# A change to a kernel

A Trainium2 kernel in raw Bass. Each change is traced through the code before it is run; then its result is given, and at the end why.

## The inputs

From the reference program:

~~~python
kernel_name = 'mk_vit_tower_d1_tok_img768_r4_7be031'
~~~

The reference program's inputs, by name, type and shape:

~~~text
x: float32 [8, 3, 128, 128]
L0_tok_W: float32 [192, 768]
L0_tok_b: float32 [192]
L0_attn_wq: float32 [192, 192]
L0_attn_bq: float32 [192]
L0_attn_wk: float32 [192, 192]
L0_attn_bk: float32 [192]
L0_attn_wv: float32 [192, 192]
L0_attn_bv: float32 [192]
L0_attn_wo: float32 [192, 192]
L0_attn_bo: float32 [192]
L0_ffn_phi: float32 [192, 32, 32]
L0_ffn_scale: float32 [1]
L0_ffn_w1: float32 [32, 192, 768]
L0_ffn_b1: float32 [32, 768]
L0_ffn_w2: float32 [32, 768, 192]
L0_ffn_b2: float32 [32, 192]
~~~

## The kernel

This version passes the check below. Parts that the changes do not touch are left out, as marked.

~~~python
import concourse.bass as bass
from concourse import mybir
from contextlib import ExitStack
F32 = mybir.dt.float32
F32R = mybir.dt.float32r
ALU = mybir.AluOpType
ACT = mybir.ActivationFunctionType
AX = mybir.AxisListType
P = 128
B, L, D = 8, 64, 192
DC = D - P
NT = B * L // P
PK = 6
E, S, H = 32, 32, 768
HT = H // P
ROWS = S * B
EG = 4
NG = E // EG
GC = EG * S
EO_IN = 2 * 16
LN_EPS = 1e-5
# ... lines 22 to 27 stand in the diff
KC, QC, VC, OC = 0, D1, 2 * D1, 3 * D1
PT = E * S // P
W1 = H + H // 2
W2 = HT * D
C_PAIRS = ((0, 2), (1, 4), (3, 5))
BANK_FIRST = (0, 2, 4)
ALL, OWN, REST = slice(0, EG * S), slice(0, S), slice(S, EG * S)
FIRST_SLOTS = (((1, ALL), (0, OWN), (2, OWN), (3, OWN)), ((0, REST), (2, REST), (3, REST)))
MORE = len(FIRST_SLOTS[1])
def vit_block(nc, xT, wtokT, tokbias, wattnA, wattnC, phi, scale, b2, wts, out):
    out_v = out.rearrange("b l d -> (b l) d").rearrange("(t p) d -> p t d", p=P)
    ctx = ExitStack()
    with ctx:
        def sb(name, shape, dt=F32):
            return ctx.enter_context(nc.sbuf_tensor(name, shape, dt))
        def sem(name):
            return ctx.enter_context(nc.semaphore(name))
        raw = sb("raw", [P, EG, W1 + W2 + HT])
# ... lines 46 to 48 left out
        xABh = sb("xABh", [P, EG, ROWS], F32R)
        xABl = sb("xABl", [P, EG, ROWS], F32R)
        xCh = sb("xCh", [P, EG, ROWS], F32R)
        xCl = sb("xCl", [P, EG, ROWS], F32R)
        hf = sb("hf", [P, 2 * HT * ROWS])
# ... lines 54 to 68 stand in the diff
        ones = sb("ones", [P, P])
        mhalf = sb("mhalf", [P, E * S // P])
        h = sb("h", [P, NT, D])
        xn = sb("xn", [P, NT, D])
# ... lines 73 to 81 left out
        b2s = sb("b2s", [E, D])
# ... lines 83 to 88 left out
        pss = sb("pss", [P, E * S // P])
        pinv = sb("pinv", [P, E * S // P])
        phs = sb("phs", [P, E * S // P])
# ... lines 92 to 94 left out
        mE = sb("mE", [P, NT, E])
        nM = sb("nM", [P, NT])
        tE = sb("tE", [P, NT, E])
        sE = sb("sE", [P, NT, E])
        rE = sb("rE", [P, NT, E])
        uE = sb("uE", [P, NT, E])
        uS = sb("uS", [P, NT])
        ru = sb("ru", [P, NT])
        xTs = pe_exp[:, 0:3, :].rearrange("p a n -> p (a n)").rearrange("p (t k n) -> p t k n", t=NT, k=PK)
# ... lines 104 to 108 left out
        eog_last, cwT_last = phT, xT2[:, 0, :]
        prob = cws
        probT = cwT
        R = ctx.enter_context(nc.psum_tensor("R", [P, 6, 512], F32))
        EO = R[:, 4:6, :]
        Y = ctx.enter_context(nc.psum_tensor("Y", [P, 2, 512], F32))
        G = 3
        SLOT_BANKS = (0, 1, 2, 5)
        wtok_in, bias_in, attn_in, phi_in, scl_in, b2_in = (
            sem(n) for n in ("wtok_in", "bias_in", "attn_in", "phi_in", "scl_in", "b2_in"))
        tok_in = [sem(f"tok_in{t}") for t in range(NT)]
        w1_in = [sem(f"w1_in{s}") for s in range(EG)]
        w2_in = [sem(f"w2_in{s}") for s in range(EG)]
        eo_in = [sem(f"eo_in{s}") for s in range(EG)]
        out_done = sem("out_done")
        const_up, id_up = sem("const_up"), sem("id_up")
        tok_mm, ve_up, rstd_up, xn1_up = (sem(n) for n in ("tok_mm", "ve_up", "rstd_up", "xn1_up"))
        ones_up, gqk_mm, gvo_mm, gqk_up, gvo_up = (sem(n) for n in ("ones_up", "gqk_mm", "gvo_mm", "gqk_up", "gvo_up"))
        t1_mm, x1T_up, k_mm, v_mm, k_up, v_up = (sem(n) for n in ("t1_mm", "x1T_up", "k_mm", "v_mm", "k_up", "v_up"))
        sc_mm, nmx_up, exp_up, pT_mm, pT_up = (sem(n) for n in ("sc_mm", "nmx_up", "exp_up", "pT_mm", "pT_up"))
        o_mm, pw_up, pwr_up = (sem(n) for n in ("o_mm", "pw_up", "pwr_up"))
        xn2_up, t2_mm, xnT_up, xnp_up, fin_up = (sem(n) for n in ("xn2_up", "t2_mm", "xnT_up", "xnp_up", "fin_up"))
        phsq_up, phss_up, pinv_up, phs_up, phin_up, phT_mm, phh_up, phl_up, xnh_up = (
# ... lines 132 to 139 stand in the diff
        f1_bank, gelu_bank, h_hi, h_hi1, h_lo = (sem(n) for n in ("f1_bank", "gelu_bank", "h_hi", "h_hi1", "h_lo"))
        f2_bank, eo_cp, eo_add = (sem(n) for n in ("f2_bank", "eo_cp", "eo_add"))
        cws_up, cwT_mm, cwT_up, comb = (sem(n) for n in ("cws_up", "cwT_mm", "cwT_up", "comb"))
        dwn_up, half_comb = sem("dwn_up"), sem("half_comb")
        sl_mm, sl_hi, sl_lo = (sem(n) for n in ("sl_mm", "sl_hi", "sl_lo"))
        block = ctx.enter_context(nc.Block())
# ... lines 146 to 154 stand in the diff
            nc.sync.dma_start(raw[:, slot, 0:W1], wts[bass.ds(e, 1), :, 0:W1]).then_inc(w1_in[slot], 16)
            nc.sync.dma_start(raw[:, slot, W1:], wts[bass.ds(e, 1), :, W1:]).then_inc(w2_in[slot], 16)
        def hidden(par, k):
            at = (par * HT + 2 * k) * ROWS
            return hf[:, at:at + 2 * ROWS].rearrange("p (t r) -> p t r", t=2)
        def first_slot_bank(q):
            return Y[:, q, :] if q < 2 else R[:, 2 + q, :]
        def slot_bank(q, first=False):
            bank = first_slot_bank(q) if first else R[:, SLOT_BANKS[q], :]
            return bank.rearrange("p (b n) -> p n b", b=4)
        def f1_bank_of(u, second, k):
            return R[:, 3 * (u ^ second) + k, :]
        def f2_bank_of(u, second, r):
            return R[:, ((0, 1), (2, 0))[second][r] if u == 0 else 3 + r, :]
# ... lines 169 to 172 left out
        def logit_banks(t):
            return ((Y[:, 0, :], Y[:, 1, :]), (R[:, 0, :], R[:, 1, :]), (R[:, 4, :], R[:, 5, :]), (R[:, 3, :], R[:, 2, :]))[t]
        def turns(*stages):
            order = [(at, stage, t) for stage, times in stages for t, at in enumerate(times)]
            for _, stage, t in sorted(order, key=lambda turn: turn[0]):
                stage(t)
        @block.sync
        def _(sp):
            def tokens_in(t):
                sp.dma_start(xTs[:, t, :, :], xT[t]).then_inc(tok_in[t], 16)
            sp.dma_start(wat[:, :], wattnA).then_inc(attn_in, 16)
            sp.dma_start(watC[:, :], wattnC).then_inc(attn_in, 16)
            sp.dma_start(wtk, wtokT).then_inc(wtok_in, 16)
            tokens_in(0)
            sp.dma_start(rb[:, :], tokbias.partition_broadcast(P)).then_inc(bias_in, 16)
            tokens_in(1)
            sp.dma_start(phT[:, :, :], phi).then_inc(phi_in, 16)
            sp.dma_start(scl[:, :], scale.partition_broadcast(P)).then_inc(scl_in, 16)
            tokens_in(2)
            tokens_in(3)
            for e in range(EG):
                load(e, e)
            sp.dma_start(b2s[:, :], b2).then_inc(b2_in, 16)
            def body(j, first, last):
                for i in range(EG):
                    e = j * EG + i
                    for r in range(2):
                        sp.wait_ge(eo_add, e * 2 + (r + 1))
                        if i == 0 and r == 0 and not last:
                            wait(sp, comb, j)
                        at = S * i + SB * r
                        sp.dma_start((eog_last if last else eog)[at:at + SB, :, :], eot[:, 2 * (i % 2) + r, :]).then_inc(eo_in[i], 16)
                    if not last:
                        sp.wait_ge(w1_lo, e + 1)
                        sp.wait_ge(w2_lo, e + 1)
                        sp.wait_ge(gelu_bank, e * 3 + 3)
# ... lines 209 to 215 stand in the diff
        def _(pool):
            nc.gpsimd.memset(ident[:, :], 0.0).then_inc(id_up, 1)
            nc.gpsimd.memset(ones[:, :], 1.0).then_inc(const_up, 1)
            nc.gpsimd.memset(mhalf[:, :], -0.5).then_inc(const_up, 1)
            pool.wait_ge(id_up, 1)
            nc.gpsimd.affine_select(out=ident[:, :], in_=ident[:, :], compare_op=ALU.not_equal, fill=1.0, base=0,
# ... lines 222 to 224 left out
            def phi_pow(_):
# ... lines 226 to 229 left out
                nc.gpsimd.tensor_tensor(phs[:, :], pinv[:, :], scl[:, 0:1].broadcast_to([P, PT]), ALU.mult).then_inc(phs_up, 1)
            def pow1(t):
# ... lines 232 to 236 left out
            def experts_of(x, j, t):
                return x[:, t, bass.ds(j * EG, EG)].unsqueeze(2).broadcast_to([P, EG, S])
            def weights(dst, j, t, scales):
                return nc.gpsimd.tensor_tensor(
                    dst[:, t, :].rearrange("p (e s) -> p e s", s=S),
                    pe_exp[:, t, bass.ds(j * GC, GC)].rearrange("p (e s) -> p e s", s=S),
                    experts_of(scales, j, t), ALU.mult)
            def w1_first(e):
# ... lines 245 to 249 left out
            def w2_first(e):
                pool.wait_ge(w2_hi, e + 1)
                full = raw[:, e, W1:W1 + W2].rearrange("p (t d) -> p t d", t=HT)
                for k in range(PIECES):
                    t = slice(HT // PIECES * k, HT // PIECES * (k + 1))
# ... lines 255 to 296 stand in the diff
        @block.scalar
        def _(act):
            def phi_squares(half):
                act.wait_ge(phi_in, 16)
# ... lines 301 to 303 left out
            def phi_scale(half):
                act.wait_ge(phs_up, 1)
                for c in range(4 * half, 4 * half + 4):
                    x = nc.scalar.activation(phT[:, c, :], phT[:, c, :], ACT.Copy, scale=phs[:, c:c + 1])
                x.then_inc(phin_up, 1)
            def phi_hi(part):
                for a in range(2):
                    n = slice(512 * a, 512 * a + 512)
                    act.wait_ge(phT_mm, 2 * part + (a + 1))
                    if part == 0:
                        nc.scalar.activation(phAh[:, n], Y[:, a, :], ACT.Copy).then_inc(phh_up, 1)
                    else:
                        nc.scalar.activation(phCs[0:DC, n], Y[0:DC, a, :], ACT.Copy).then_inc(phh_up, 1)
            def spread(t):
                act.wait_ge(xn2_up, t + 1)
                nc.scalar.activation(xnp[:, t, D:], xnp[:, t, P:D], ACT.Copy).then_inc(xnp_up, 1)
            def w1_split(e, par, slot, grp):
                act.wait_ge(w1_in[slot], grp * 16 + 16)
                wait(act, f1_bank, (e - 2) * 3 + 3 if not isinstance(e, int) or e >= 2 else 0)
                nc.scalar.activation(w1h[:, par, :], raw[:, slot, 0:W1], ACT.Copy).then_inc(w1_hi, 1)
            def w2_split(e, par, slot, grp):
                act.wait_ge(w2_in[slot], grp * 16 + 16)
                wait(act, f2_bank, (e - 2) * 2 + 2 if not isinstance(e, int) or e >= 2 else 0)
                nc.scalar.activation(w2s[:, par, :, 0:D],
                                     raw[:, slot, W1:W1 + W2].rearrange("p (t d) -> p t d", t=HT),
                                     ACT.Copy).then_inc(w2_hi, 1)
            def gelu(n, par, slot, grp):
                act.wait_ge(w2_in[slot], grp * 16 + 16)
                wait(act, h_lo, (n - 2) * 3 + 3 if not isinstance(n, int) or n >= 2 else 0)
                for k in range(3):
# ... lines 334 to 340 left out
                    g.then_inc(gelu_bank, 1)
                act.wait_ge(gelu_bank, n * 3 + 2)
                wait(act, f2_bank, (n - 2) * 2 + 2 if not isinstance(n, int) or n >= 2 else 0)
                nc.scalar.activation(hh[:, par, 2:4, :], hidden(par, 1), ACT.Copy).then_inc(h_hi1, 1)
            def slots_hi(jj):
                for q in range(4):
                    x = (xABh, xCh)[q // 2]
                    act.wait_ge(sl_mm, jj * 4 + (q + 1))
                    nc.scalar.activation(images(x, q % 2), slot_bank(q), ACT.Copy).then_inc(sl_hi, 1)
            def slots_hi_first(part):
                for k, (q, n) in enumerate(FIRST_SLOTS[part]):
                    x = (xABh, xCh)[q // 2]
                    act.wait_ge(sl_mm, q + 1)
                    if part:
                        act.wait_ge(sl_lo, k + 2)
                    nc.scalar.activation(images(x, q % 2)[:, n, :], slot_bank(q, True)[:, n, :],
                                         ACT.Copy).then_inc(sl_hi, 1)
            def values(t):
                act.wait_ge(v_mm, t + 1)
                nc.scalar.activation(v[:, t, :], v_bank(t), ACT.Copy).then_inc(v_up, 1)
            def x1T(t):
                act.wait_ge(t1_mm, t + 1)
                nc.scalar.activation(xT2[:, 0, P * t:P * t + P], R[:, t, 2 * P:3 * P], ACT.Copy)
                nc.scalar.activation(xT2[0:DC, 1, P * t:P * t + P], R[0:DC, t, 3 * P:4 * P],
                                     ACT.Copy).then_inc(x1T_up, 1)
            def fold_vo(_):
                act.wait_ge(gvo_mm, 1)
                nc.scalar.activation(gvo[:, 0, :], EO[:, 0, 0:D], ACT.Copy)
                nc.scalar.activation(gvo[0:DC1, 1, :], EO[0:DC1, 1, 0:D], ACT.Copy).then_inc(gvo_up, 1)
            def keys(t):
# ... lines 371 to 373 left out
                nc.scalar.activation(kC[:, c], R[0:DC1, t, P:2 * P], ACT.Copy).then_inc(k_up, 1)
# ... lines 375 to 383 left out
            def pT(t):
                act.wait_ge(pT_mm, t + 1)
                nc.scalar.activation(probT[:, P * t:P * t + P], R[:, t, P:2 * P], ACT.Copy).then_inc(pT_up, 1)
            def xnT(t):
                act.wait_ge(t2_mm, t + 1)
                nc.scalar.activation(xABh[:, t, :], R[:, t, 2 * P:4 * P], ACT.Copy).then_inc(xnh_up, 1)
            def near_exp(t):
                act.wait_ge(lgm_up, t + 1)
                nc.scalar.activation(pe_exp[:, t, 0:GC], pe_exp[:, t, 0:GC], ACT.Exp).then_inc(lge_up, 1)
            def far_copy(step):
# ... lines 394 to 398 left out
                n = slice(512, 1024) if half else slice(GC, 512)
                nc.scalar.activation(pe_exp[:, t, n], logit_banks(t)[half][:, n.start - 512 * half:], ACT.Copy).then_inc(far_cp, 1)
            def far_exps(t):
                act.wait_ge(far_sub, t + 1)
                nc.scalar.activation(pe_exp[:, t, GC:], pe_exp[:, t, GC:], ACT.Exp).then_inc(far_exp, 1)
            def expert_max(t):
                act.wait_ge(nM_up, t + 1)
                nc.scalar.activation(tE[:, t, :], mE[:, t, :], ACT.Exp, bias=nM[:, t:t + 1]).then_inc(tE_up, 1)
            def gelu_table(_):
                nc.scalar.preload_act_table(ACT.Gelu)
            turns((fold_vo, (9.3,)), (phi_squares, (12.1, 15.1,)), (phi_scale, (21.5, 23.4,)),
# ... lines 410 to 416 left out
            def body(j, first, last):
                for u in range(2):
                    a, i = j * EG + 2 * u, 2 * u
                    more = not (last and u == 1)
                    grp, nxt = j + u, (2 * u + 2) % EG
                    def low_copy(second, r):
                        e = a + second
                        act.wait_ge(f2_bank, e * 2 + (r + 1))
                        wait(act, eo_add, e * 2 + (r - 1))
                        nc.scalar.activation(eol[:, r, :], f2_bank_of(u, second, r)[:, D:2 * D],
                                             ACT.Copy).then_inc(eo_cp, 1)
                    gelu(a, 0, i, j)
                    gelu(a + 1, 1, i + 1, j)
                    if more:
                        w1_split(a + 2, 0, nxt, grp)
                    low_copy(0, 0)
                    if more:
                        w1_split(a + 3, 1, nxt + 1, grp)
# ... lines 435 to 449 stand in the diff
                    low_copy(1, 1)
                    if more:
                        w2_split(a + 3, 1, nxt + 1, grp)
            groups(act, body)
        @block.vector
        def _(dve):
            links = [0]
            def link(ins):
                links[0] += 1
                ins.then_inc(link_s, 1)
                dve.wait_ge(link_s, links[0])
# ... lines 461 to 470 left out
            def h_split(n, par):
                wait(dve, f2_bank, (n - 2) * 2 + 2 if not isinstance(n, int) or n >= 2 else 0)
                def hi(k):
                    dve.wait_ge(gelu_bank, n * 3 + (k + 1))
# ... lines 475 to 492 left out
            def slots_lo_first(part):
# ... lines 494 to 498 left out
            def stats1(t):
# ... lines 500 to 504 left out
                link(nc.vector.bn_aggr(mv[:, t, :], st[:, t, :]))
                nc.vector.tensor_scalar(ve[:, t:t + 1], mv[:, t, 1:2], LN_EPS, None, ALU.add).then_inc(ve_up, 1)
            def norm1(t):
                dve.wait_ge(rstd_up, t + 1)
                nc.vector.tensor_scalar(xn[:, t, :], h[:, t, :], mv[:, t, 0:1], rstd[:, t:t + 1], ALU.subtract,
                                        ALU.mult).then_inc(xn1_up, 1)
            def score_max(t):
                dve.wait_ge(sc_mm, t + 1)
                for a in range(2):
                    r = slice(L * a, L * a + L)
                    x = nc.vector.tensor_reduce(nmx[r, t:t + 1], R[r, t, L * a:L * a + L], AX.X, ALU.max, negate=True)
                x.then_inc(nmx_up, 1)
            def prob_sums(t):
                dve.wait_ge(exp_up, t + 1)
                link(nc.vector.reciprocal(arec[:, t:t + 1], asum[:, t:t + 1]))
            def residual(t):
                dve.wait_ge(o_mm, t + 1)
                link(nc.vector.scalar_tensor_tensor(h[:, t, :], R[:, t, 2 * P:2 * P + D], arec[:, t:t + 1], h[:, t, :],
                                                    ALU.mult, ALU.add))
                link(nc.vector.bn_stats(st[:, t, :], h[:, t, :]))
                link(nc.vector.bn_aggr(mv[:, t, :], st[:, t, :]))
                nc.vector.tensor_scalar(pw[:, t:t + 1], mv[:, t, 1:2], float(D), L2_EPS2 * LN_EPS, ALU.mult,
                                        ALU.max).then_inc(pw_up, 1)
            def norm2(t):
                dve.wait_ge(pwr_up, t + 1)
                nc.vector.tensor_scalar(xnp[:, t, 0:D], h[:, t, :], mv[:, t, 0:1], pwr[:, t:t + 1], ALU.subtract,
                                        ALU.mult).then_inc(xn2_up, 1)
            def by_expert(x, a, b):
                return x[:, S * a:S * b].rearrange("p (e s) -> p e s", s=S)
            def less_near_max(t):
# ... lines 535 to 537 left out
                lg = by_expert(logit_banks(t)[0], 0, EG)
                link(nc.vector.tensor_reduce(mE[:, t, 0:EG], lg, AX.X, ALU.max))
                nc.vector.tensor_tensor(by_expert(pe_exp[:, t, :], 0, EG), lg,
                                        mE[:, t, 0:EG].unsqueeze(2).broadcast_to([P, EG, S]),
                                        ALU.subtract).then_inc(lgm_up, 1)
            def far_max(t):
                dve.wait_ge(far_cp, 2 * t + 2)
                nc.vector.tensor_reduce(mE[:, t, EG:], by_expert(pe_exp[:, t, :], EG, E), AX.X, ALU.max).then_inc(far_mx, 1)
            def less_far_max(t):
                dve.wait_ge(far_mx, t + 1)
                lg = by_expert(pe_exp[:, t, :], EG, E)
                nc.vector.tensor_tensor(lg, lg, mE[:, t, EG:].unsqueeze(2).broadcast_to([P, E - EG, S]),
                                        ALU.subtract).then_inc(far_sub, 1)
            def token_max(t):
                dve.wait_ge(far_mx, t + 1)
                dve.wait_ge(lgm_up, t + 1)
                nc.vector.tensor_reduce(nM[:, t:t + 1], mE[:, t, :], AX.X, ALU.max, negate=True).then_inc(nM_up, 1)
            def sum_of(t, a, b):
                link(nc.vector.tensor_reduce(sE[:, t, a:b], by_expert(pe_exp[:, t, :], a, b), AX.X, ALU.add))
                return nc.vector.reciprocal(rE[:, t, a:b], sE[:, t, a:b])
# ... lines 558 to 568 stand in the diff
                nc.vector.tensor_copy(gqk[0:DC1, 1, :], Y[0:DC1, 1, 0:D1]).then_inc(gqk_up, 1)
            def phi_sums(_):
                dve.wait_ge(phsq_up, 2)
                nc.vector.tensor_scalar(pss[:, :], pss[:, :], L2_EPS2, None, ALU.max).then_inc(phss_up, 1)
            def phi_lo(part):
                for a in range(2):
                    n = slice(512 * a, 512 * a + 512)
                    dve.wait_ge(phh_up, 2 * part + (a + 1))
                    if part == 0:
                        nc.vector.tensor_tensor(phAl[:, n], Y[:, a, :], phAh[:, n].bitcast(F32),
                                                ALU.subtract).then_inc(phl_up, 1)
                    else:
                        nc.vector.tensor_tensor(phCs[DC:P, n], Y[0:DC, a, :], phCs[0:DC, n].bitcast(F32),
                                                ALU.subtract).then_inc(phl_up, 1)
            def xnT_lo(t):
# ... lines 584 to 607 stand in the diff
                    more = not (last and u == 1)
                    grp, nxt = j + u, (2 * u + 2) % EG
                    def add_low(second, r):
                        e = a + second
                        dve.wait_ge(eo_cp, e * 2 + (r + 1))
                        if u == 1:
                            dve.wait_ge(eo_in[second], j * EO_IN + EO_IN)
                        elif not first:
                            dve.wait_ge(eo_in[2 + second], j * EO_IN)
# ... lines 617 to 624 stand in the diff
                        dve.wait_ge(w2_lo, 2)
                    if more:
                        w1_split(a + 2, 0, nxt, grp)
                    add_low(0, 0)
                    if more:
                        w1_split(a + 3, 1, nxt + 1, grp)
                    add_low(0, 1)
                    if u == 1 and not last:
                        slots_lo(j + 1)
                    if more:
                        w2_split(a + 2, 0, nxt, grp)
                    add_low(1, 0)
# ... lines 637 to 650 stand in the diff
            pe.wait_ge(const_up, 1)
            for _ in range(WARM_UP):
                mm(R[:, 0, 0:P], ones[:, :], ones[:, :], start=True, stop=True)
            def fold(bank, left, right, width):
                mm(bank[:, 0, :], wat[:, left:left + P], wat[:, right:right + width], start=True, stop=False)
                mm(bank[:, 0, :], watC[:, left:left + P], watC[:, right:right + width], start=False, stop=True)
                mm(bank[0:DC1, 1, :], wat[:, left + P:left + D1], wat[:, right:right + width], start=True, stop=False)
                return mm(bank[0:DC1, 1, :], watC[:, left + P:left + D1], watC[:, right:right + width], start=False,
                          stop=True)
            def fold_qk(_):
                pe.wait_ge(attn_in, 32)
                fold(Y[:, :, 0:D1], KC, QC, D1).then_inc(gqk_mm, 1)
            def fold_vo(_):
                fold(EO[:, :, 0:D], VC, OC, D).then_inc(gvo_mm, 1)
            def tok(t):
# ... lines 666 to 668 left out
                for k in range(PK):
                    x = mm(R[:, t, 0:D], xTs[:, t, k, :], wtk[:, k, :], start=(k == 0), stop=(k == PK - 1))
                x.then_inc(tok_mm, 1)
            def transposes(bank, src, t, done):
                nc.tensor.transpose(bank[:, 0:P], src[:, t, 0:P], ident[:, :])
                nc.tensor.transpose(bank[0:DC, P:2 * P], src[:, t, P:D], ident[:, :]).then_inc(done, 1)
            def phi_T(part):
# ... lines 676 to 678 left out
                for a in range(2):
# ... lines 680 to 683 left out
                    for c in range(4 * a, 4 * a + 4):
                        n = slice(P * (c % 4), P * (c % 4) + P)
                        if part == 0:
                            x = nc.tensor.transpose(Y[:, a, n], phT[:, c, 0:P], ident[:, :])
                        else:
                            x = nc.tensor.transpose(Y[0:DC, a, n], phT[:, c, P:D], ident[:, :])
                    x.then_inc(phT_mm, 1)
            def t1(t):
# ... lines 692 to 694 left out
                transposes(R[:, t, 2 * P:4 * P], xn, t, t1_mm)
            def keys(t):
# ... lines 697 to 701 left out
                mm(R[:, t, 0:P], gqk[:, 0, 0:P], xT2[:, 0, c], start=True, stop=False)
                mm(R[:, t, 0:P], gqk[0:DC1, 1, 0:P], xT2[0:DC1, 1, c], start=False, stop=True)
                mm(R[0:DC1, t, P:2 * P], gqk[:, 0, P:D1], xT2[:, 0, c], start=True, stop=False)
                mm(R[0:DC1, t, P:2 * P], gqk[0:DC1, 1, P:D1], xT2[0:DC1, 1, c], start=False, stop=True).then_inc(k_mm, 1)
            def vv(t):
# ... lines 707 to 711 left out
                wait(pe, v_up, t - 1)
                bank = v_bank(t)
                mm(bank, xT2[:, 0, c], gvo[:, 0, :], start=True, stop=False)
                mm(bank, xT2[0:DC1, 1, c], gvo[0:DC1, 1, :], start=False, stop=True).then_inc(v_mm, 1)
            def scores(t):
                c = slice(P * t, P * t + P)
                pe.wait_ge(k_up, t + 1)
                mm(R[:, t, 0:P], xT2[:, 0, c], kA[:, c], start=True, stop=False)
                mm(R[:, t, 0:P], xT2[0:DC1, 1, c], kC[:, c], start=False, stop=True).then_inc(sc_mm, 1)
            def pT(t):
                pe.wait_ge(exp_up, t + 1)
                nc.tensor.transpose(R[:, t, P:2 * P], prob[:, t, :], ident[:, :]).then_inc(pT_mm, 1)
            def attend(t):
# ... lines 725 to 727 left out
                mm(R[:, t, 2 * P:2 * P + D], probT[:, c], v[:, t, :], start=True, stop=True).then_inc(o_mm, 1)
            def t2(t):
                pe.wait_ge(xn2_up, t + 1)
                nc.tensor.transpose(R[:, t, 2 * P:3 * P], xnp[:, t, 0:P], ident[:, :])
                pe.wait_ge(xnp_up, t + 1)
                nc.tensor.transpose(R[:, t, 3 * P:4 * P], xnp[:, t, P:2 * P], ident[:, :]).then_inc(t2_mm, 1)
            def logits(step):
# ... lines 735 to 740 left out
                bank = logit_banks(t)[a]
                n = slice(512 * a, 512 * a + 512)
                mm(bank, xABh[:, t, 0:P], phAh[:, n], start=True, stop=False)
                mm(bank, xABh[:, t, 0:P], phAl[:, n], start=False, stop=False)
# ... lines 745 to 750 stand in the diff
                    cols = slice(P * part, P * part + P)
                    for t in range(NT):
                        if part == 0:
                            pe.wait_ge(dwn_up, jj * NT + (t + 1))
                        for par in range(2):
                            rows = slice(L * par, L * par + L)
                            x = mm(R[:, SLOT_BANKS[2 * part + par], GC * t:GC * t + GC], xnp[rows, t, cols],
                                   dwn[rows, t, :], start=True, stop=True)
                            if t == NT - 1:
                                x.then_inc(sl_mm, 1)
            def slots_first(t):
                if t == 0:
                    pe.wait_ge(far_cp, 6)
                pe.wait_ge(dwn_up, t + 1)
                pe.wait_ge(xnp_up, t + 1)
                for part in range(2):
                    for par in range(2):
                        rows = slice(L * par, L * par + L)
                        bank = first_slot_bank(2 * part + par)
                        x = mm(bank[:, GC * t:GC * t + GC], xnp[rows, t, P * part:P * part + P], dwn[rows, t, :],
                               start=True, stop=True)
                        if t == NT - 1:
                            x.then_inc(sl_mm, 1)
            turns((tok, (9.3, 11.6, 14.4, 19.5,)), (fold_qk, (5.6,)), (fold_vo, (7.8,)),
                  (t1, (14.0, 19.1, 24.4, 24.9,)), (keys, (16.6, 22.8, 27.0, 28.4,)),
                  (vv, (17.7, 21.6, 33.2, 34.1,)), (scores, (18.4, 25.4, 29.6, 32.6,)),
# ... lines 777 to 783 stand in the diff
                def tile_of(second, t):
                    return f1_bank_of(u, second, t // 2)[:, (t % 2) * ROWS:(t % 2) * ROWS + ROWS]
                def full_rows(second):
                    slot = 2 * u + second
                    for t in range(HT):
                        c = slice(P * t, P * t + P)
                        for p, (w, x) in enumerate(a_products):
                            y = mm(tile_of(second, t), w[:, second, c], x[:, slot, :],
                                   start=(not second and p == 0 and t % 2 == 0), stop=(second == 1 and p == 2),
                                   skip_group_check=True)
                        if second and t % 2:
                            y.then_inc(f1_bank, 1)
                def half_rows(second):
                    slot = 2 * u + second
                    for q, pair in enumerate(C_PAIRS):
# ... lines 799 to 801 left out
                        for p, (w, x) in enumerate(c_products):
                            for half, t in enumerate(pair):
                                rows = slice(DC * half, DC * half + DC)
                                y = mm(tile_of(second, t), w[rows, second, c], x[rows, slot, :],
                                       start=(second == 1 and p == 0 and t in BANK_FIRST),
                                       stop=(second == 0 and p == 2), skip_group_check=True)
# ... lines 808 to 811 left out
                first = isinstance(a, int) and a == 0
                pe.wait_ge(w1_lo, a + 1)
                wait(pe, gelu_bank, a * 3)
                if first:
# ... lines 816 to 823 stand in the diff
                half_rows(0)
                pe.wait_ge(w1_lo, a + 2)
                wait(pe, eo_add, a * 2)
                if first:
                    pe.wait_ge(sl_lo, 4 + MORE)
                    pe.wait_ge(far_cp, 2 * NT)
                half_rows(1)
                full_rows(1)
            def f2(e, u, second, r):
                par = second
                bank = f2_bank_of(u, second, r)
# ... lines 835 to 838 left out
                for t in range(HT):
                    if r == 0 and t % 2 == 0:
                        pe.wait_ge(h_lo, e * 3 + (t // 2 + 1))
                    rows = slice(P * r, P * r + P)
                    mm(bank[:, 0:2 * D], hh[:, par, t, rows], w2s[:, par, t, :], start=(t == 0), stop=False)
# ... lines 844 to 849 stand in the diff
                    for i in experts:
                        pe.wait_ge(eo_in[i], j * EO_IN + EO_IN)
                    rows = slice(S * experts[0], S * (experts[-1] + 1))
# ... lines 853 to 880 stand in the diff
                    f1_pair(a, j, u)
                    if u == 0 and not (first or last):
# ... lines 883 to 901 stand in the diff
    import numpy as np
    import concourse.bacc as bacc
    from concourse.bass_utils import run_bass_kernel_spmd
    def t(name):
# ... lines 906 to 916 left out
    w2p = w2.reshape(E, HT, P, D).transpose(0, 2, 1, 3).reshape(E, P, HT * D)
    w1c = w1[:, P:, :].reshape(E, DC, HT, P)[:, :, np.array(C_PAIRS), :]
    w1c = w1c.transpose(0, 3, 1, 2, 4).reshape(E, P, H // 2)
    b1p = b1.reshape(E, HT, P).transpose(0, 2, 1)
# ... lines 921 to 939 left out
~~~

## The check

Each version is built for the chip and then run in the instruction-level simulator with its race detector on. The run must end, and the outputs must be finite and agree with the reference within bounds. A version can fail by a data race, a semaphore race, a deadlock, NaN or inf, wrong values, a read of memory that it has not written, or a refusal by the build. The simulator fills memory that was never written with NaN and refuses most reads of bytes that still belong to an earlier tile.

## Change 1, to the kernel above

~~~diff
--- before.py
+++ after.py
@@ -22,6 +22,7 @@
 L2_EPS2 = 1e-24
 WARM_UP = 10
 PIECES = 6
+FILL = 5
 SB = S // 2
 D1 = D + 1
 DC1 = DC + 1
@@ -54,15 +55,12 @@
         hh = sb("hh", [P, 2, HT, ROWS], F32R)
         hl = sb("hl", [P, 2, HT, ROWS], F32R)
         eol = sb("eol", [P, 2, D])
-        tree = sb("tree", [P, E - 2 * EG, S // 2])
         eot = sb("eot", [P, 4, D])
         eog = sb("eog", [P, B, D])
         cws = sb("cws", [P, NT, GC])
         cwT = sb("cwT", [P, NT * P])
         dwn = sb("dwn", [P, NT, GC])
         pe_exp = sb("pe_exp", [P, NT, E * S])
-        gate = sb("gate", [P, NT, E])
-        gexp = sb("gexp", [P, NT, E])
         gateT = sb("gateT", [E, NT * P])
         xnp = sb("xnp", [P, NT, D + DC])
         ident = sb("ident", [P, P])
@@ -132,8 +130,8 @@
             sem(n) for n in ("phsq_up", "phss_up", "pinv_up", "phs_up", "phin_up", "phT_mm", "phh_up", "phl_up", "xnh_up"))
         lg_mm, lgm_up, lge_up, nM_up, tE_up, rE_up, gate_up, gT_mm, gT_up = (
             sem(n) for n in ("lg_mm", "lgm_up", "lge_up", "nM_up", "tE_up", "rE_up", "gate_up", "gT_mm", "gT_up"))
-        far_cp, far_mx, far_sub, far_exp, rE1_up, rest_sum, tree_up = (
-            sem(n) for n in ("far_cp", "far_mx", "far_sub", "far_exp", "rE1_up", "rest_sum", "tree_up"))
+        far_cp, far_mx, far_sub, far_exp, sum_up, sinv_up = (
+            sem(n) for n in ("far_cp", "far_mx", "far_sub", "far_exp", "sum_up", "sinv_up"))
         link_s = sem("dve_link")
         w1_hi, w1_lo, w2_hi, w2_lo = (sem(n) for n in ("w1_hi", "w1_lo", "w2_hi", "w2_lo"))
         pair_mm = sem("pair_mm")
@@ -146,9 +144,11 @@
         def wait(eng, s, value):
             if not isinstance(value, int) or value > 0:
                 eng.wait_ge(s, value)
-        def groups(eng, body):
+        def groups(eng, body, apart=1):
             body(0, True, False)
-            with eng.Fori(1, NG - 1) as j:
+            for j in range(1, apart):
+                body(j, False, False)
+            with eng.Fori(apart, NG - 1) as j:
                 body(j, False, False)
             body(NG - 1, False, True)
         def load(slot, e):
@@ -209,7 +209,7 @@
                         load(i, e + EG)
             groups(sp, body)
             for n, t in enumerate((slice(0, 2), slice(2, 3), slice(3, 4))):
-                sp.wait_ge(fin_up, n + 1)
+                sp.wait_ge(fin_up, t.stop)
                 sp.dma_start(out_v[:, t, :], xn[:, t, :]).then_inc(out_done, 16)
             sp.wait_ge(out_done, 48)
         @block.gpsimd
@@ -255,42 +255,20 @@
                     x = nc.gpsimd.tensor_tensor(w2s[:, e, t, D:2 * D], full[:, t, :], w2s[:, e, t, 0:D].bitcast(F32),
                                                 ALU.subtract)
                 x.then_inc(w2_lo, 1)
-            halvings = [0]
-            def sums_rest(t):
-                wait(pool, rest_sum, t)
-                x = pe_exp[:, t, 2 * GC:].rearrange("p (e s) -> p e s", s=S)
-                width = S
-                while width > 1:
-                    width //= 2
-                    to = tree[:, :, 0:width] if width > 1 else sE[:, t, 2 * EG:E].unsqueeze(2)
-                    y = nc.gpsimd.tensor_tensor(to, x[:, :, 0:width], x[:, :, width:2 * width], ALU.add)
-                    x = tree
-                    if width > 1:
-                        halvings[0] += 1
-                        y.then_inc(tree_up, 1)
-                        pool.wait_ge(tree_up, halvings[0])
-                y.then_inc(rest_sum, 1)
             def first_dwn(t):
                 pool.wait_ge(rE_up, t + 1)
                 weights(dwn, 0, t, rE).then_inc(dwn_up, 1)
-            turns((w1_first, (19.7, 34.9,)), (w2_first, (38.1,)), (pow1, (12.8, 15.1, 17.9, 23.1,)),
+            turns((w1_first, (19.7, 34.9,)), (w2_first, (38.1, 42.0,)), (pow1, (12.8, 15.1, 17.9, 23.1,)),
                   (phi_pow, (18.1,)), (pow2, (25.8, 33.5, 37.5, 40.8,)), (first_dwn, (41.4, 46.3, 46.8, 50.0,)))
+            pool.wait_ge(tE_up, NT)
             def body(j, first, last):
-                if first:
-                    pool.wait_ge(rE1_up, 1)
-                    pool.wait_ge(sl_mm, 4)
-                    for t in range(NT):
-                        weights(dwn, 1, t, rE).then_inc(dwn_up, 1)
-                    w2_first(1)
-                    for t in range(NT):
-                        sums_rest(t)
-                    pool.wait_ge(gate_up, 1)
                 wait(pool, cwT_mm, j)
                 for t in range(NT):
-                    x = weights(cws, j, t, gexp)
+                    x = weights(cws, j, t, tE)
                 x.then_inc(cws_up, 1)
-                if not (first or last):
+                if not last:
                     pool.wait_ge(sl_mm, j * 4 + 4)
+                    pool.wait_ge(sinv_up, j + 1)
                     for t in range(NT):
                         weights(dwn, j + 1, t, rE).then_inc(dwn_up, 1)
             groups(pool, body)
@@ -435,15 +413,14 @@
                     low_copy(0, 1)
                     if u == 1 and not last:
                         slots_hi(j + 1)
-                    if first and u == 1:
+                    if last and u == 0:
                         act.wait_ge(gT_mm, 1)
-                        nc.scalar.activation(gateT[:, :], Y[0:E, 0, :], ACT.Copy).then_inc(gT_up, 1)
-                    if u == (1 if first else 0):
+                        nc.scalar.activation(gateT[:, :], R[0:E, 4, :], ACT.Copy).then_inc(gT_up, 1)
+                    if u == 0:
                         act.wait_ge(cwT_mm, j + 1)
                         if not last:
                             wait(act, comb, j)
-                        nc.scalar.activation(cwT_last if last else cwT[:, :], Y[:, 1, :] if first else R[:, G, :],
-                                             ACT.Copy).then_inc(cwT_up, 1)
+                        nc.scalar.activation(cwT_last if last else cwT[:, :], R[:, G, :], ACT.Copy).then_inc(cwT_up, 1)
                     if more:
                         w2_split(a + 2, 0, nxt, grp)
                     low_copy(1, 0)
@@ -558,11 +535,12 @@
             def sums(t):
                 dve.wait_ge(lge_up, t + 1)
                 sum_of(t, 0, EG).then_inc(rE_up, 1)
-            def sums_next(_):
-                dve.wait_ge(far_exp, NT)
-                link(nc.vector.tensor_reduce(sE[:, :, EG:2 * EG],
-                                             pe_exp[:, :, GC:2 * GC].rearrange("p t (e s) -> p t e s", s=S), AX.X, ALU.add))
-                nc.vector.reciprocal(rE[:, :, EG:2 * EG], sE[:, :, EG:2 * EG]).then_inc(rE1_up, 1)
+            def sums_of(j):
+                nc.vector.tensor_reduce(sE[:, :, bass.ds(j * EG, EG)],
+                                        pe_exp[:, :, bass.ds(j * GC, GC)].rearrange("p t (e s) -> p t e s", s=S), AX.X,
+                                        ALU.add).then_inc(sum_up, 1)
+                dve.wait_ge(sum_up, j)
+                nc.vector.reciprocal(rE[:, :, bass.ds(j * EG, EG)], sE[:, :, bass.ds(j * EG, EG)]).then_inc(sinv_up, 1)
             def fold_qk(_):
                 dve.wait_ge(gqk_mm, 1)
                 nc.vector.tensor_copy(gqk[:, 0, :], Y[:, 0, 0:D1])
@@ -584,24 +562,20 @@
                 dve.wait_ge(xnh_up, t + 1)
                 nc.vector.tensor_tensor(xABl[:, t, :], R[:, t, 2 * P:4 * P], xABh[:, t, :].bitcast(F32),
                                         ALU.subtract).then_inc(xnT_up, 1)
-            def gates(_):
+            def totals():
                 dve.wait_ge(tE_up, NT)
-                dve.wait_ge(rest_sum, NT)
-                link(nc.vector.reciprocal(rE[:, :, 2 * EG:], sE[:, :, 2 * EG:]))
                 link(nc.vector.tensor_tensor(uE[:, :, :], sE[:, :, :], tE[:, :, :], ALU.mult))
                 link(nc.vector.tensor_reduce(uS[:, :], uE[:, :, :], AX.X, ALU.add))
-                link(nc.vector.reciprocal(ru[:, :], uS[:, :]))
-                rub = ru[:, :].unsqueeze(2).broadcast_to([P, NT, E])
-                nc.vector.tensor_tensor(gate[:, :, :], uE[:, :, :], rub, ALU.mult)
-                nc.vector.tensor_tensor(gexp[:, :, :], tE[:, :, :], rub, ALU.mult).then_inc(gate_up, 1)
+                nc.vector.reciprocal(ru[:, :], uS[:, :]).then_inc(gate_up, 1)
             turns((fold_qk, (7.8,)), (phi_sums, (17.8,)), (phi_lo, (29.1, 34.6,)),
                   (stats1, (11.6, 13.9, 16.7, 21.7,)), (norm1, (13.5, 15.9, 23.1, 23.8,)),
                   (score_max, (19.2, 26.1, 30.4, 33.5,)), (prob_sums, (21.2, 27.8, 33.4, 38.0,)),
                   (residual, (24.5, 32.2, 36.1, 39.5,)), (norm2, (26.6, 34.2, 38.2, 41.8,)),
                   (xnT_lo, (31.2, 39.1, 43.2, 44.4,)), (less_near_max, (37.4, 43.8, 45.1, 47.8,)),
                   (sums, (38.6, 45.7, 46.3, 49.4,)), (far_max, (40.7, 46.7, 49.9, 53.6,)),
-                  (less_far_max, (42.2, 48.4, 51.4, 54.9,)), (token_max, (43.7, 51.1, 51.2, 54.7,)),
-                  (slots_lo_first, (52.7, 56.0,)), (sums_next, (57.6,)))
+                  (less_far_max, (42.2, 48.4, 50.1, 52.5,)), (token_max, (43.7, 51.1, 51.2, 54.7,)),
+                  (slots_lo_first, (49.5, 52.8,)))
+            dve.wait_ge(far_exp, NT)
             def body(j, first, last):
                 for u in range(2):
                     a, i = j * EG + 2 * u, 2 * u
@@ -617,8 +591,6 @@
                         nc.vector.tensor_tensor(eot[:, 2 * second + r, :], f2_bank_of(u, second, r)[:, 0:D], eol[:, r, :],
                                                 ALU.add).then_inc(eo_add, 1)
                     h_split(a, 0)
-                    if first and u == 1:
-                        gates(0)
                     h_split(a + 1, 1)
                     if first and u == 0:
                         dve.wait_ge(w1_lo, 2)
@@ -637,14 +609,19 @@
                     add_low(1, 1)
                     if more:
                         w2_split(a + 3, 1, nxt + 1, grp)
+                    if u == 0 and not last:
+                        sums_of(j + 1)
+                    if u == 0 and last:
+                        totals()
             groups(dve, body)
-            dve.wait_ge(half_comb, 1)
-            nc.vector.tensor_tensor(xn[:, 0:2, :], Y[:, 0, 0:2 * D].rearrange("p (a d) -> p a d", a=2), h[:, 0:2, :],
-                                    ALU.add).then_inc(fin_up, 1)
-            dve.wait_ge(comb, NG)
-            for t in range(2, NT):
-                nc.vector.tensor_tensor(xn[:, t, :], Y[:, 1, D * (t - 2):D * (t - 1)], h[:, t, :],
-                                        ALU.add).then_inc(fin_up, 1)
+            for t in range(NT):
+                if t == 0:
+                    dve.wait_ge(half_comb, 1)
+                    dve.wait_ge(gate_up, 1)
+                elif t == 2:
+                    dve.wait_ge(comb, NG)
+                nc.vector.scalar_tensor_tensor(xn[:, t, :], Y[:, t // 2, D * (t % 2):D * (t % 2) + D], ru[:, t:t + 1],
+                                               h[:, t, :], ALU.mult, ALU.add).then_inc(fin_up, 1)
         @block.tensor
         def _(pe):
             mm = nc.tensor.matmul
@@ -745,6 +722,9 @@
                 mm(bank, xABl[:, t, 0:P], phAh[:, n], start=False, stop=False)
                 mm(bank, xABh[:, t, P:2 * P], phCs[:, n], start=False, stop=False)
                 mm(bank, xABl[:, t, P:2 * P], phCs[:, n], start=False, stop=True).then_inc(lg_mm, 1)
+            def keep_busy(_):
+                for _ in range(FILL):
+                    mm(R[:, 1, 0:P], ones[:, :], ones[:, :], start=True, stop=True)
             def slots(jj):
                 pe.wait_ge(gelu_bank, jj * 12)
                 for part in range(2):
@@ -777,7 +757,7 @@
                   (pT, (22.4, 28.1, 32.2, 37.2,)), (attend, (23.8, 31.5, 35.5, 38.8,)),
                   (t2, (30.2, 35.1, 39.3, 42.6,)), (phi_T, (26.0, 30.5,)),
                   (logits, (36.1, 37.6, 39.6, 40.9, 43.8, 45.1, 46.3, 49.1,)),
-                  (slots_first, (47.6, 47.6, 47.6, 50.6,)))
+                  (slots_first, (47.6, 47.6, 47.6, 50.6,)), (keep_busy, (50.7,)))
             def f1_pair(a, j, u):
                 c_products = ((w1h, xCh), (w1h, xCl), (w1l, xCh))
                 a_products = ((w1h, xABh), (w1h, xABl), (w1l, xABh))
@@ -816,8 +796,10 @@
                     pe.wait_ge(far_cp, 2 * NT - 1)
                 if u == 0:
                     pe.wait_ge(sl_lo, 2 if first else j * 4 + 4 + MORE)
-                elif not (isinstance(a, int) and a < EG):
+                else:
                     pe.wait_ge(cwT_up, j + 1)
+                    if isinstance(j, int) and j == NG - 1:
+                        pe.wait_ge(gT_up, 1)
                 full_rows(0)
                 if first:
                     pe.wait_ge(sl_lo, 4)
@@ -844,6 +826,7 @@
                     x = mm(bank[:, 0:D], hl[:, par, t, rows], w2s[:, par, t, 0:D], start=False, stop=(t == HT - 1))
                 x.then_inc(f2_bank, 1)
             def combine(j, last):
+                first = isinstance(j, int) and j == 0
                 pe.wait_ge(cwT_up, j + 1)
                 weights, outputs = (cwT_last, eog_last) if last else (cwT, eog)
                 for experts in ((range(EG - 1), range(EG - 1, EG)) if last else (range(EG),)):
@@ -853,28 +836,29 @@
                     for b in range(B):
                         half, at = L * (b % 2), D * ((b // 2) % 2)
                         x = mm(Y[half:half + L, b // 4, at:at + D], weights[rows, L * b:L * b + L], outputs[rows, b, :],
-                               start=False, stop=last and experts[-1] == EG - 1, skip_group_check=True)
+                               start=first and b % 4 < 2, stop=last and experts[-1] == EG - 1,
+                               skip_group_check=True)
                         if last and experts[-1] == EG - 1 and b == B // 2 - 1:
                             x.then_inc(half_comb, 1)
                 x.then_inc(comb, 1)
-            def gate_transposes():
+            def sum_transposes():
                 pe.wait_ge(gate_up, 1)
+                pe.wait_ge(gelu_bank, (NG - 1) * 12 + 6)
                 for t in range(NT):
-                    x = nc.tensor.transpose(Y[0:E, 0, P * t:P * t + P], gate[:, t, :], ident[:, :])
+                    x = nc.tensor.transpose(R[0:E, 4, P * t:P * t + P], uE[:, t, :], ident[:, :])
                 x.then_inc(gT_mm, 1)
-            def weight_transposes(j, bank):
+            def weight_transposes(j):
                 pe.wait_ge(cws_up, j + 1)
-                wait(pe, gelu_bank, j * 12 + 4 if not (isinstance(j, int) and j == 0) else 0)
+                pe.wait_ge(gelu_bank, j * 12 + 4)
                 for t in range(NT):
-                    x = nc.tensor.transpose(bank[:, P * t:P * t + P], cws[:, t, :], ident[:, :])
+                    x = nc.tensor.transpose(R[:, G, P * t:P * t + P], cws[:, t, :], ident[:, :])
                 x.then_inc(cwT_mm, 1)
             def output_bias():
                 pe.wait_ge(gT_up, 1)
-                pe.wait_ge(cwT_up, 1)
                 pe.wait_ge(b2_in, 16)
                 for t in range(NT):
                     mm(Y[:, t // 2, D * (t % 2):D * (t % 2) + D], gateT[:, P * t:P * t + P], b2s[:, :],
-                       start=(t % 2 == 0), stop=False, skip_group_check=True)
+                       start=False, stop=False, skip_group_check=True)
             def body(j, first, last):
                 for u in range(2):
                     a = j * EG + 2 * u
@@ -883,19 +867,17 @@
                         combine(j - 1, False)
                     f2(a, u, 0, 0)
                     f2(a, u, 0, 1)
-                    if u == 0 and not first:
-                        weight_transposes(j, R[:, G, :])
+                    if u == 0:
+                        weight_transposes(j)
                     if u == 1 and not last:
                         slots(j + 1)
-                    if u == 1 and first:
-                        gate_transposes()
-                        weight_transposes(j, Y[:, 1, :])
                     f2(a + 1, u, 1, 0)
+                    if u == 0 and last:
+                        sum_transposes()
                     f2(a + 1, u, 1, 1)
-                    if u == 1 and first:
-                        output_bias()
-            groups(pe, body)
+            groups(pe, body, 2)
             combine(NG - 2, False)
+            output_bias()
             combine(NG - 1, True)
 _INS = ["xT", "wtokT", "tokbias", "wattnA", "wattnC", "phi", "scale", "b2", "wts"]
 def kernel(**inputs):
~~~

### Trace

1. The hunks in order.
- Constants: `FILL = 5`.
- Buffers: `tree`, `gate` and `gexp` go.
- Semaphores: `rE1_up`, `rest_sum` and `tree_up` go; `sum_up` and `sinv_up` come.
- `groups` gains `apart`.
- Sync tail: waits `fin_up` at 2, 3, 4.
- Pool: `sums_rest` goes, `w2_first` gets a turn at 42.0, `cws` is scaled by `tE`, `dwn` waits on `sinv_up`.
- Scalar: `gateT` comes from R bank 4 in the last group; `cwT` always comes from R bank 3 at u=0.
- Vector: `sums_of`, `totals`, new times for `less_far_max` and `slots_lo_first`, a wait on `far_exp`, and a final scale by `ru`.
- Tensor: `keep_busy` into R bank 1, changed waits in `f1_pair`, start flags in `combine`, `sum_transposes`, `output_bias` moved to the end, `groups(pe, body, 2)`.

2. Arithmetic of the rescaling. Group weights are now `pe_exp * tE`, and the bias weight is `uE = sE * tE`. The final instruction multiplies by `ru = 1/uS` and adds `h`. The old gates were `uE * ru` and `tE * ru`, so moving `ru` outside the sum keeps the value. `totals` runs at j=7, after `sums_of(1)` to `sums_of(7)` from j=0 to 6, and columns 0:4 come from `sums(t)`. All 32 columns of `sE` are written.

3. Counts of `sum_up` and `sinv_up`. In `sums_of(1)` the reduce raises `sum_up` to 1 and the wait asks for 1. In the middle trip j=3, `sums_of(4)` reaches 4 and waits for 4. In the last, `sums_of(7)` reaches 7. The reciprocal then raises `sinv_up` to the same number, and Pool waits `sinv_up >= j + 1`. These agree.

4. Does Pool overwrite `cws` while it is still read as `prob`? `pool.wait_ge(tE_up, NT)` follows `nM_up`, then `lgm_up` for all tiles. That rests on logits, which need `xn2_up`, and `residual` waited for `o_mm`. The reads of `prob` by `pT` precede `o_mm`. Closed.

5. Start flags in `combine(0)`, which runs at j=1 with Python integers because `apart=2`. b=0 writes partitions 0-63 of Y bank 0 with start; b=1 does partitions 64-127; b=2 and 3 write columns 192:384 without start; b=4 and 5 start bank 1. The Trainium skill's PSUM page says a first matmul clears the bits of the whole bank on the quadrants written, and a later one without the flag overwrites where the bit is clear. So b=2, 3, 6 and 7 overwrite, and later groups accumulate. `output_bias` with `start=False` then adds. Closed.

6. R bank 3 in the first group. `pe.wait_ge(gelu_bank, j * 12 + 4)` at j=0 waits for 4, which is the first bank of expert 1, `f1_bank_of(0, 1, 0)` = bank 3. f2 of u=0 uses banks 0, 1, 2 and 0. `f1_pair` at u=1 rewrites bank 3 only after `cwT_up >= j + 1`. In the last group bank 4 is written after count 84+6=90 and rewritten after `gT_up`. Closed.

7. `keep_busy` writes R bank 1 at 50.7, after `slots_first(0)` waited `far_cp >= 6`. Tiles 0 to 2 have by then been copied out, tile 3 uses banks 3 and 2, and the first slots use Y, R4 and R5. The following `full_rows(0)` starts bank 1 again at t=2. Nothing reads the filler. Closed.

8. Pool's `w2_first(1)` at 42.0 waits `w2_hi >= 2`. The Scalar turns that raise it are left out, so this is undecided.

9. The Vector turn list. `turns` sorts by time alone, `key=lambda turn: turn[0]`, and emits straight into one queue. The new times are `(less_far_max, (42.2, 48.4, 50.1, 52.5,))` and `(slots_lo_first, (49.5, 52.8,))`, while `(far_max, (40.7, 46.7, 49.9, 53.6,))` stays. Is each producer still ahead of its consumer?
- t=0: `far_max` 40.7, `less_far_max` 42.2. In order.
- t=1: 46.7, then 48.4. In order.
- t=2: 49.9, then 50.1. In order.
- t=3: `less_far_max` at 52.5, `far_max` at 53.6. Reversed; the old time was 54.9.

10. What the reversal does. Emission from 49.4 is `sums(3)`, `slots_lo_first(0)` 49.5, `far_max(2)` 49.9, `less_far_max(2)` 50.1, `token_max(1)` 51.1, `token_max(2)` 51.2, `less_far_max(3)` 52.5, `slots_lo_first(1)` 52.8, `far_max(3)` 53.6, `token_max(3)` 54.7. `less_far_max(3)` opens with `dve.wait_ge(far_mx, t + 1)`, that is 4. The printed increment of `far_mx` is `.then_inc(far_mx, 1)` in `far_max`, reached three times by then. The fourth sits behind the wait in the same Vector stream, and the stream does not pass a wait.

11. Could another engine supply the fourth? The printed Scalar and Pool code never increments `far_mx`; it is the handshake of a Vector reduction with Vector readers. With the earlier order four increments met four waits exactly, and a spare one would have made those waits loose. Nothing printed supplies it.

12. Who is blocked next? Vector never issues `slots_lo_first(1)` or `far_max(3)`. `far_sub` stays at 3, so Scalar's `far_exps(3)` waits for 4. `nM_up` and `tE_up` stop short, so Pool waits at `tE_up >= NT`. Tensor stalls at `sl_lo`.

13. The neighbour move of `slots_lo_first(0)` to 49.5 is sound in order: `slots_first` needs `dwn_up` 4, which needs `rE_up` 4 from `sums(3)` at 49.4, just ahead.

14. Weighing. The rescaling, start flags and bank reuse close on printed lines. The fault in step 10 is a wait placed ahead of its only increment in one in-order queue, so it is met on every schedule and before the group loops start. No earlier race or illegal operand was found. The forecast is that the run stops making progress with Vector waiting for `far_mx` to reach 4.

Verdict before the run: it deadlocks (chance of passing: 3 in 100).

### Result

The version deadlocked.

~~~text
DeadlockException: Deadlock detected!
simulate(): machine quiescent with 17 timeline(s) still parked — deadlock:
  core 0 I-1262: parked on SemWait { wait: SyncWait { sync_type: semaphore, id: 172, ant_name: Some("far_mx"), wait_mode: sem_ge_imm, wait_value: Some(4), wait_reg: None }, receive_overhead_ns: 7 }
  core 0 I-1955: parked on SemWait { wait: SyncWait { sync_type: semaphore, id: 199, ant_name: Some("sl_lo"), wait_mode: sem_ge_imm, wait_value: Some(7), wait_reg: None }, receive_overhead_ns: 12 }
  core 0 I-331: parked on SemWait { wait: SyncWait { sync_type: semaphore, id: 166, ant_name: Some("tE_up"), wait_mode: sem_ge_imm, wait_value: Some(4), wait_reg: None }, receive_overhead_ns: 35 }
[cut]
~~~

## Trying a fix

Step 10: Vector's `far_mx` wait for 4 precedes its own fourth increment; `sl_lo` 7 and `tE_up` 4 follow. `far_max(3)` must move ahead. The same slip: `totals()` follows `add_low(1, 1)`, whose `f2` stands behind `sum_transposes()` and its `gate_up` wait; `totals()` must precede Vector's `add_low` calls.

~~~diff
--- before.py
+++ after.py
@@ -573,6 +573,6 @@
                   (residual, (24.5, 32.2, 36.1, 39.5,)), (norm2, (26.6, 34.2, 38.2, 41.8,)),
                   (xnT_lo, (31.2, 39.1, 43.2, 44.4,)), (less_near_max, (37.4, 43.8, 45.1, 47.8,)),
-                  (sums, (38.6, 45.7, 46.3, 49.4,)), (far_max, (40.7, 46.7, 49.9, 53.6,)),
-                  (less_far_max, (42.2, 48.4, 50.1, 52.5,)), (token_max, (43.7, 51.1, 51.2, 54.7,)),
+                  (sums, (38.6, 45.7, 46.3, 49.4,)), (far_max, (40.7, 46.7, 49.9, 52.3,)),
+                  (less_far_max, (42.2, 48.4, 50.1, 52.5,)), (token_max, (43.7, 51.1, 51.2, 52.6,)),
                   (slots_lo_first, (49.5, 52.8,)))
             dve.wait_ge(far_exp, NT)
@@ -593,4 +593,6 @@
                     h_split(a, 0)
                     h_split(a + 1, 1)
+                    if u == 0 and last:
+                        totals()
                     if first and u == 0:
                         dve.wait_ge(w1_lo, 2)
@@ -612,6 +614,4 @@
                     if u == 0 and not last:
                         sums_of(j + 1)
-                    if u == 0 and last:
-                        totals()
             groups(dve, body)
             for t in range(NT):
~~~

`far_max(3)`, `less_far_max(3)` and `token_max(3)` now precede `slots_lo_first(1)`, as in the passing kernel, so left-out Scalar turns see that order. `totals()` needs only finished sums and `tE_up`, so `gate_up` arrives before Tensor's `sum_transposes()` and Scalar's `gT_mm` wait can hold up `add_low(1, 0)`. Counts and buffers are unchanged. The remaining risk is a left-out wait in `f2`, or a race in the group loops, which the failed run never entered fully. Chance of passing: 84 in 100.

The patched version passed the check.

The run confirms both moves together; neither was run alone, nor was the patched version run on a chip. It cures the fault, and gives up the change's order of `slots_lo_first(1)` ahead of `token_max(3)`, for left-out Scalar turns. "`totals()` must precede Vector's `add_low` calls" is too strong: on printed lines it need only precede `add_low(1, 0)`, since Scalar's `gT_mm` wait follows `low_copy(0, 1)`. Directly after `add_low(0, 1)` is another place. It should not go behind the Vector `w2_split(a + 2, 0, nxt, grp)` that follows: Scalar's part of that split also comes after the `gT_mm` wait, and Vector's body, which may wait for it, is left out.

## Why change 1 failed

The rule is in the code: `turns` sorts by time alone and emits each engine's stages into one stream, so an engine cannot pass its own wait. Before the change 53.6 against 54.9 kept `far_max(3)` ahead of `less_far_max(3)`.

The second fault has the same rule, reached through other engines. At j=7, u=0, Tensor waits for `gate_up` before it issues `f2(a + 1, u, 1, 1)`, and Scalar waits for `gT_mm` before `low_copy(1, 0)`. So what raises `gate_up` may depend on neither. Before the change `gates(0)` stood between the two `h_split` calls, ahead of every `add_low` of its pair; the change put its successor `totals()` behind them all. The failed run stopped before this place, so the second cycle rests on the printed lines.

A chip would hang as well: the hangs page of the Trainium skill names unsatisfiable semaphore waits as a usual cause.

The trace in hindsight. The forecast was right. Steps 9 and 10 decided it, by the real cause.

Step 2 is false in "`totals` runs at j=7": with the order printed, Vector could not reach it even with `far_mx` cured, because `add_low(1, 1)` depends on an f2 held behind `gate_up`. Steps 6 and 14 also passed over this second deadlock; the patched version moves `totals()` and passes. Step 11 miscounts in "four increments met four waits exactly": `less_far_max` and `token_max` each wait on `far_mx` for four tiles, so there are eight waits, for the values 1 to 4 twice. Its conclusion, that nothing printed supplies a fourth increment, stands.

Step 13 rested on left-out bodies; the message settles it, since Tensor is parked at `sl_lo` 7, past its wait for 4. Step 8 was rightly left open; the park on `tE_up` 4 must be Pool's, since Vector is parked on `far_mx`, so Pool had passed `w2_first(1)`.

To carry over. When stages are ordered by hand-written times on one engine, compare each consumer's time with its same-engine producer's for every tile. For a wait inserted between two steps of one engine, follow its increment back through the other engines to see whether it needs the later step.
